# Move the per-node copies of sums and counts from VectorE to ScalarE, and read the window iota of the one-hot compare from PSUM

A Trainium2 kernel in raw Bass, reviewed for correctness before it was run.

## The reference

~~~python
import numpy as np
import jax
import jax.numpy as jnp
def _softmax(x, axis=-1):
    return jax.nn.softmax(x, axis=axis)
def _gelu(x):
    return jax.nn.gelu(x, approximate=True)
def _silu(x):
    return jax.nn.silu(x)
def _sigmoid(x):
    return jax.nn.sigmoid(x)
def _layernorm(x, axis=-1, eps=1e-05):
    m = jnp.mean(x, axis=axis, keepdims=True)
    v = jnp.var(x, axis=axis, keepdims=True)
    return (x - m) / jnp.sqrt(v + eps)
def _scatter_add(tgt, idx, src, axis=0):
    return tgt.at[idx].add(src)
def _segment_sum(src, seg, n):
    return jax.ops.segment_sum(src, seg, n)
kernel_name = 'mk_gnn_preln_d1_gnn_r8_69c336'
def setup_inputs(seed: int=0):
    np.random.seed(seed)
    _w = jnp.asarray
    def _rec_inputs():
        import jax
        import jax.numpy as jnp
        _gk = jax.random.key(seed)
        x = -0.0003713 + 1 * jax.random.normal(jax.random.fold_in(_gk, 1), (12500, 128), jnp.float32)
        _s = jax.random.randint(jax.random.fold_in(_gk, 2), (100000,), 0, 12500, jnp.int32)
        _d = jax.random.randint(jax.random.fold_in(_gk, 3), (100000,), 0, 12500, jnp.int32)
        _loop = jnp.arange(12500, dtype=jnp.int32)
        src = jnp.concatenate([_s, _d, _loop])
        dst = jnp.concatenate([_d, _s, _loop])
        _o = jnp.argsort(dst, stable=True)
        src = src[_o]
        dst = dst[_o]
        return (x, src, dst)
    x, src, dst = _rec_inputs()
    def _L0_gnn_setup():
        import jax, jax.numpy as jnp
        import numpy as np
        N = 12500
        E = 100000
        IN = 128
        OUT = 128
        def layer_norm(x, g, b, eps=1e-05):
            m = x.mean(-1, keepdims=True)
            v = jnp.mean((x - m) ** 2, axis=-1, keepdims=True)
            return (x - m) * jax.lax.rsqrt(v + eps) * g + b
        key = jax.random.key(seed)
        ks = jax.random.split(key, 8)
        s = 1.0 / np.sqrt(IN)
        x = jax.random.normal(ks[0], (N, IN), jnp.float32)
        edge_index = jax.random.randint(ks[1], (2, E), 0, N)
        batch = jnp.zeros((N,), jnp.int32)
        W1a = jax.random.normal(ks[2], (IN, IN), jnp.float32) * s
        W1b = jax.random.normal(ks[3], (IN, IN), jnp.float32) * s
        ln1_g = jnp.ones((IN,), jnp.float32)
        ln1_b = jnp.zeros((IN,), jnp.float32)
        ln2_g = jnp.ones((IN,), jnp.float32)
        ln2_b = jnp.zeros((IN,), jnp.float32)
        w = jnp.ones((IN,), jnp.float32)
        W2a = jax.random.normal(ks[4], (IN, 2 * IN), jnp.float32) * (1.0 / np.sqrt(2 * IN))
        W2b = jax.random.normal(ks[5], (OUT, IN), jnp.float32) * s
        return {'x': x, 'edge_index': edge_index, 'batch': batch, 'W1a': W1a, 'W1b': W1b, 'ln1_g': ln1_g, 'ln1_b': ln1_b, 'w': w, 'ln2_g': ln2_g, 'ln2_b': ln2_b, 'W2a': W2a, 'W2b': W2b}
    _L0_gnn_all = _L0_gnn_setup()
    _L0_gnn_in = {k: v for k, v in _L0_gnn_all.items() if k in ('W1a', 'W1b', 'ln1_g', 'ln1_b', 'w', 'ln2_g', 'ln2_b', 'W2a', 'W2b')}
    del _L0_gnn_all
    return {'x': x, 'src': src, 'dst': dst, 'L0_gnn_W1a': _L0_gnn_in['W1a'], 'L0_gnn_W1b': _L0_gnn_in['W1b'], 'L0_gnn_ln1_g': _L0_gnn_in['ln1_g'], 'L0_gnn_ln1_b': _L0_gnn_in['ln1_b'], 'L0_gnn_w': _L0_gnn_in['w'], 'L0_gnn_ln2_g': _L0_gnn_in['ln2_g'], 'L0_gnn_ln2_b': _L0_gnn_in['ln2_b'], 'L0_gnn_W2a': _L0_gnn_in['W2a'], 'L0_gnn_W2b': _L0_gnn_in['W2b']}
def reference(x, src, dst, L0_gnn_W1a, L0_gnn_W1b, L0_gnn_ln1_g, L0_gnn_ln1_b, L0_gnn_w, L0_gnn_ln2_g, L0_gnn_ln2_b, L0_gnn_W2a, L0_gnn_W2b):
    import jax
    import jax.numpy as jnp
    def _L0_gnn_ref(x, edge_index, batch, W1a, W1b, ln1_g, ln1_b, w, ln2_g, ln2_b, W2a, W2b):
        import jax, jax.numpy as jnp
        import numpy as np
        N = 12500
        E = 100000
        IN = 128
        OUT = 128
        def layer_norm(x, g, b, eps=1e-05):
            m = x.mean(-1, keepdims=True)
            v = jnp.mean((x - m) ** 2, axis=-1, keepdims=True)
            return (x - m) * jax.lax.rsqrt(v + eps) * g + b
        n = x.shape[0]
        row, col = (edge_index[0], edge_index[1])
        msg = x[row]
        msg = jax.nn.relu(msg @ W1a.T) @ W1b.T
        sums = jax.ops.segment_sum(msg, col, num_segments=n)
        cnt = jax.ops.segment_sum(jnp.ones((msg.shape[0], 1), msg.dtype), col, num_segments=n)
        agg = sums / jnp.maximum(cnt, 1.0)
        agg = layer_norm(agg, ln1_g, ln1_b)
        fx = layer_norm(x + (x - agg) * w, ln2_g, ln2_b)
        out = jnp.concatenate([fx, agg], axis=1)
        return jax.nn.relu(out @ W2a.T) @ W2b.T
    edge_index = jnp.stack([src, dst])
    batch0 = jnp.zeros((12500,), jnp.int32)
    h = jnp.maximum(_layernorm(x, axis=-1), 0.0)
    x = x + _L0_gnn_ref(h, edge_index, batch0, L0_gnn_W1a, L0_gnn_W1b, L0_gnn_ln1_g, L0_gnn_ln1_b, L0_gnn_w, L0_gnn_ln2_g, L0_gnn_ln2_b, L0_gnn_W2a, L0_gnn_W2b)
    return x
_drawn_inputs = setup_inputs
def setup_inputs(seed=0):
    import zlib
    import numpy as np
    out = dict(_drawn_inputs(seed))
    spreads = {'L0_gnn_ln1_g': (1.0, 0.2),
     'L0_gnn_ln1_b': (0.0, 0.1),
     'L0_gnn_w': (1.0, 0.2),
     'L0_gnn_ln2_g': (1.0, 0.2),
     'L0_gnn_ln2_b': (0.0, 0.1)}
    factors = {}
    for name, (base, spread) in spreads.items():
        noise = np.random.default_rng([zlib.crc32(name.encode()), seed]).standard_normal(out[name].shape)
        drawn = base * np.exp(spread * noise) if base else spread * noise
        out[name] = jnp.asarray(drawn.astype(out[name].dtype))
    for name, factor in factors.items():
        out[name] = (out[name] * factor).astype(out[name].dtype)
    return out
~~~

## The kernel before

This version passed the check below.

Parts that the change does not touch are left out, as marked.

~~~python
from contextlib import ExitStack
import concourse.bass as bass
from concourse import mybir
F32 = mybir.dt.float32
I32 = mybir.dt.int32
ALU = mybir.AluOpType
ACT = mybir.ActivationFunctionType
AX = mybir.AxisListType
ds = bass.ds
P = 128
EPS = 1e-5
WIN = 64
BATCH = 7
CHUNKS = ((0, 6), (6, 6), (12, 5))
def gnn_kernel(nc, x, src, dst, W1a, W1b, ln1_g, ln1_b, w, ln2_g, ln2_b, W2a, W2b, out):
    N, D = x.shape
    E, = src.shape
    NT = -(-N // P)
    NPAD = NT * P
    LAST = N - (NT - 1) * P
    ET = -(-E // P)
    TPG = sum(n for _, n in CHUNKS)
    NG = -(-ET // TPG)
    NC = len(CHUNKS)
    EB = -(-ET // P)
    NB = NT // BATCH
    FULL = E // P
    TAIL = E - FULL * P
    LASTK = ET - (NG - 1) * TPG
    RAW = TPG - 1
    NR = NG - 1
    NR0 = 9
    ACC = max(NPAD, N + WIN)
# ... lines 34 to 37 left out
    table = nc.dram_tensor("messages", [NPAD, D], F32, kind="Internal").ap()
    with ExitStack() as ctx:
        def sb(name, shape, dt=F32):
            return ctx.enter_context(nc.sbuf_tensor(name, shape, dt))
        def sem(name):
            return ctx.enter_context(nc.semaphore(name))
# ... lines 44 to 77 left out
        ones = sb("ones", [P, P])
        win = sb("win", [P, WIN])
        eps = sb("eps", [P, 1])
        w_nat = early(acc, 5 * EB * P, 5, P)
        w_T = sb("w_T", [P, 5, P])
        vec = sb("vec", [P, 5])
# ... lines 84 to 99 left out
        hT = sb("hT", [P, 2, P])
        sum_now = sb("sum_now", [P, 2, P])
        cnt_now = sb("cnt_now", [1, 2, P])
        st2 = sb("st2", [P, 2, 6])
        mv2 = sb("mv2", [P, 2, 2])
# ... lines 105 to 117 left out
        drow = e_h[0:1, :].bitcast(I32)
        gT = e_hT
        ps = ctx.enter_context(nc.psum_tensor("ps", [P, 8, 512], F32))
        flat = ps[:, :, :].rearrange("p b c -> p (b c)")
        psT = [flat[:, 0:BATCH * P], flat[:, 1024:1024 + BATCH * P]]
        psR = [flat[:, 2048:2048 + BATCH * P], flat[:, 3072:3072 + BATCH * P]]
        psS = [ps[:, q, 0:NC * WIN] for q in range(2)]
        psC = [ps[0:1, q, 256:256 + NC * WIN] for q in range(2)]
        pEh, pEr = ps[:, 2, 0:P], ps[:, 2, 128:256]
        pSum, pY, pOut = ([ps[:, bank, a:a + P] for bank in (3, 4, 0, 2)] for a in (0, 128, 256))
        pCnt = [ps[:, bank, 384:385] for bank in (3, 4, 0, 2)]
        pH, pZ1, pZ2, pHid = ([ps[:, bank, a:a + P] for bank in (5, 6, 5, 7)] for a in (0, 128, 256, 384))
        def bank(t, q):
            return q + 2 if late(t) else q
        src_pad, dst_pad, x_pad = sem("src_pad"), sem("dst_pad"), sem("x_pad")
        src_in, dst_in = sem("src_in"), sem("dst_in")
        w_in, vec_in = sem("w_in"), sem("vec_in")
        ident_zero, consts = sem("ident_zero"), sem("consts")
        src_cast, dst_cast = sem("src_cast"), sem("dst_cast")
        src_turned, dst_turned = sem("src_turned"), sem("dst_turned")
        idx_set, dst_set = sem("idx_set"), sem("dst_set")
        base_sent = sem("base_sent")
        prep = sem("prep")
        bad_set, bad_summed, flag_set = sem("bad_set"), sem("bad_summed"), sem("flag_set")
        w_turned, w_set = sem("w_turned"), sem("w_set")
        vec_set, diag_set = sem("vec_set"), sem("diag_set")
        acc_zero = sem("acc_zero")
        x_in = [sem("x_in0"), sem("x_in1")]
        m_stats, m_joined, m_var, m_std, m_rstd, m_norm = (sem(n) for n in ("m_stats", "m_joined", "m_var", "m_std", "m_rstd", "m_norm"))
        m_h, m_hT, m_hTs, m_r, m_relu = (sem(n) for n in ("m_h", "m_hT", "m_hTs", "m_r", "m_relu"))
        r_out = [sem("r_out0"), sem("r_out1")]
        idx_ready = sem("idx_ready")
        got = [[sem(f"got{q}_{k}") for k in range(TPG)] for q in range(2)]
        gathers_begun = sem("gathers_begun")
        hot_made = sem("hot_made")
        hot_ready = sem("hot_ready")
        group_used = sem("group_used")
        sums_done, cnts_done = sem("sums_done"), sem("cnts_done")
        xn_in = [sem("xn_in0"), sem("xn_in1")]
        first_in, x_src_in, x_last_in = sem("first_in"), sem("x_src_in"), sem("x_last_in")
        e_var, e_std, e_rstd, e_norm, e_hs, e_turned, e_copied, e_made, e_msg = (
            sem(n) for n in ("e_var", "e_std", "e_rstd", "e_norm", "e_hs", "e_turned", "e_copied", "e_made", "e_msg"))
        u_h, u_hT, u_hTs = sem("u_h"), sem("u_hT"), sem("u_hTs")
        u_sums = sem("u_sums")
        u_raw, u_small, u_var, u_std, u_scale, u_z1, u_z1T, u_aT, u_y = (
            sem(n) for n in ("u_raw", "u_small", "u_var", "u_std", "u_scale", "u_z1", "u_z1T", "u_aT", "u_y"))
        u_var2, u_std2, u_scale2, u_z2, u_z2T, u_fT, u_hid, u_hids, u_o, u_res = (
            sem(n) for n in ("u_var2", "u_std2", "u_scale2", "u_z2", "u_z2T", "u_fT", "u_hid", "u_hids", "u_o", "u_res"))
        res_out = [sem("res_out0"), sem("res_out1")]
        g_idx, g_row, g_got, g_turned, g_copied, g_sum, g_cnt = (
            sem(n) for n in ("g_idx", "g_row", "g_got", "g_turned", "g_copied", "g_sum", "g_cnt"))
        vectors = (ln1_g, ln1_b, w, ln2_g, ln2_b)
        weights = (W1a, W1b, W2b, W2a[:, 0:D], W2a[:, D:2 * D])
# ... lines 171 to 173 left out
        def _(sp):
            sp.dma_start(idx_first[:, :], src[0:NR0 * TPG * P].rearrange("(g k p) -> p g k", k=TPG, p=P)[:, :, RAW],
                         allow_slow_non_contiguous=True).then_inc(first_in, 16)
            def load_edges(a, raw, pad, came):
# ... lines 178 to 205 left out
            AHEAD = 4
# ... lines 207 to 225 left out
            def load_tile(t, q):
                sp.dma_start(xn[:, q, :], x[ds(t * P, P), :]).then_inc(xn_in[q], 16)
            def store_tile(t, q, last=False):
                rows = LAST if last else P
                sp.wait_ge(u_res, t + 1)
                sp.dma_start(out[ds(t * P, rows), :], res[0:rows, q, :]).then_inc(res_out[q], 16)
            sp.wait_ge(flag_set, 1)
            flag = sp.value_load(flag_i[0:1, 0:1], min_val=0, max_val=1)
            with sp.If(flag != 0):
                sp.dma_start(drow[:, :], dst[0:P].rearrange("(o e) -> o e", o=1)).then_inc(g_row, 16)
                with sp.Fori(1, FULL) as j:
                    sp.wait_ge(g_sum, j)
                    sp.dma_start(drow[:, :], dst[ds(j * P, P)].rearrange("(o e) -> o e", o=1)).then_inc(g_row, 16)
                sp.wait_ge(g_sum, FULL)
                sp.dma_start(drow[:, 0:TAIL], dst[FULL * P:E].rearrange("(o e) -> o e", o=1)).then_inc(g_row, 16)
            load_tile(0, 0)
# ... lines 242 to 308 left out
        def _(pe):
            pe.wait_ge(consts, 5)
            pe.wait_ge(src_cast, 1)
            def turn_edges(f, turned):
                for b in range(EB):
                    last = nc.tensor.transpose(flat[:, b * P:(b + 1) * P], f[:, b, :], ident[:, :])
                last.then_inc(turned, 1)
            turn_edges(src_f, src_turned)
            pe.wait_ge(w_in, 16 * len(weights))
            for k in range(len(weights)):
                last = nc.tensor.transpose(flat[:, 2048 + k * P:2048 + (k + 1) * P], w_nat[:, k, :], ident[:, :])
            last.then_inc(w_turned, 1)
            pe.wait_ge(idx_set, 1)
            pe.wait_ge(w_set, 1)
            def turn_h(i, q):
# ... lines 324 to 327 left out
                for k in range(BATCH):
                    last = nc.tensor.transpose(psT[q][:, k * P:(k + 1) * P], hb[:, q, k, :], ident[:, :])
                last.then_inc(m_hT, 1)
            def multiply_h(i, q):
                b = 2 * i + q
# ... lines 333 to 335 left out
                for k in range(BATCH):
                    last = nc.tensor.matmul(psR[q][:, k * P:(k + 1) * P], hTb[:, q, k * P:(k + 1) * P], W1aT,
                                            start=True, stop=True)
                last.then_inc(m_r, 1)
            for q in range(2):
                turn_h(0, q)
# ... lines 342 to 350 left out
            for c, (first, _) in enumerate(CHUNKS):
                last = nc.tensor.matmul(ps[:, 6, c * NG:(c + 1) * NG], ones[0:1, :],
                                        key[0:1, first:NG * TPG:TPG], start=True, stop=True)
            last.then_inc(base_sent, 1)
            pe.wait_ge(bad_set, 1)
            nc.tensor.matmul(ps[0:1, 7, 0:1], ones[:, 0:1], bad[:, 3:4], start=True, stop=True).then_inc(bad_summed, 1)
            pe.wait_ge(diag_set, 2)
            pe.wait_ge(flag_set, 1)
            def sums(t, q):
                pe.wait_ge(u_sums, 2 * t + 2)
                nc.tensor.matmul(pSum[bank(t, q)], sum_now[:, q, :], W1bT, start=True, stop=True)
                nc.tensor.matmul(pCnt[bank(t, q)], cnt_now[:, q, :], ones[0:1, 0:1], start=True, stop=True).then_inc(u_raw, 1)
            def turn_node_h(t, q):
                pe.wait_ge(u_h, t + 1)
# ... lines 365 to 391 left out
            raw_steps = {12: turn_raw, 15: multiply_raw}
            def group(i, q, first=False, nodes=1, tiles=TPG, plan=None):
                g = 2 * i + q
                pe.wait_ge(hot_ready, g + 1)
                if not first:
                    pe.wait_ge(sums_done, NC * (g - 1))
                    pe.wait_ge(cnts_done, NC * (g - 1))
                for c, (k0, n) in enumerate(CHUNKS):
                    for k in range(k0, min(k0 + n, tiles)):
# ... lines 401 to 434 left out
            with pe.Else():
                def turn_tile(j, first):
                    pe.wait_ge(g_got, 16 * (j + 1))
                    if not first:
                        pe.wait_ge(g_copied, j)
                    nc.tensor.transpose(ps[:, 0, 0:P], gat[:, 0, 0, :], ident[:, :]).then_inc(g_turned, 1)
                turn_tile(0, True)
                with pe.Fori(1, ET) as j:
# ... lines 443 to 451 left out
        def _(act):
            act.wait_ge(consts, 5)
            def std(i, q):
                b = 2 * i + q
                act.wait_ge(m_var, b + 1)
                nc.scalar.activation(sd1[:, q, :], var1[:, q, :], ACT.Sqrt, bias=eps[:, 0:1]).then_inc(m_std, 1)
            def normalise(i, q):
                b = 2 * i + q
                act.wait_ge(m_norm, b + 1)
                if not (isinstance(i, int) and b < 2):
                    act.wait_ge(m_hT, b - 1)
                for k in range(BATCH):
                    t = b * BATCH + k
                    last = nc.scalar.activation(hb[:, q, k, :], cnt_rows[:, ds(t * D, D)], ACT.Relu,
                                                scale=rs_all[:, ds(t, 1)], bias=nm_all[:, ds(t, 1)])
                last.then_inc(m_h, 1)
            def relu(i, q):
                b = 2 * i + q
                act.wait_ge(m_r, b + 1)
                if not (isinstance(i, int) and b < 2):
                    act.wait_ge(r_out[q], 16 * i)
                nc.scalar.activation(rb[:, q, :, :].rearrange("p t d -> p (t d)"), psR[q], ACT.Relu).then_inc(m_relu, 1)
            std(0, 0)
# ... lines 475 to 478 left out
            for q in range(2):
                normalise(1, q)
                std(1 + q, 1 - q)
                relu(0, q)
            with act.Fori(2, NB // 2 - 1) as i:
                for q in range(2):
                    normalise(i, q)
                    std(i + q, 1 - q)
                    relu(i - 1, q)
            i = NB // 2 - 1
            normalise(i, 0)
            std(i, 1)
            relu(i - 1, 0)
            normalise(i, 1)
            relu(i - 1, 1)
            relu(i, 0)
            relu(i, 1)
            def node_h(t, q, i):
                if late(t):
                    act.wait_ge(x_last_in, 32)
                else:
                    act.wait_ge(xn_in[q], 16 * (i + 1))
                nc.scalar.activation(hn[:, q, :], x_of(t, q), ACT.Relu, scale=rs_all[:, ds(t, 1)],
                                     bias=nm_all[:, ds(t, 1)]).then_inc(u_h, 1)
            def keep_node_h(t, q, i):
                act.wait_ge(u_hT, t + 1)
                nc.scalar.copy(hT[:, q, :], pH[bank(t, q)]).then_inc(u_hTs, 1)
            def std_sum(t, q, i):
                act.wait_ge(u_small, 3 * t + 3)
                nc.scalar.activation(small[:, q, 3:4], small[:, q, 2:3], ACT.Sqrt).then_inc(u_std, 1)
            def scale_agg(t, q, i):
                act.wait_ge(u_z1T, t + 1)
                nc.scalar.activation(aT[:, q, :], pZ1[bank(t, q)], ACT.Identity, scale=vec[:, 0:1],
                                     bias=vec[:, 1:2]).then_inc(u_aT, 1)
            def std_mix(t, q, i):
                act.wait_ge(u_var2, t + 1)
                nc.scalar.activation(small[:, q, 5:6], mv3[:, q, 1:2], ACT.Sqrt, bias=eps[:, 0:1]).then_inc(u_std2, 1)
            def scale_fx(t, q, i):
                act.wait_ge(u_z2T, t + 1)
                nc.scalar.activation(fT[:, q, :], pZ2[bank(t, q)], ACT.Identity, scale=vec[:, 3:4],
                                     bias=vec[:, 4:5]).then_inc(u_fT, 1)
            def relu_hidden(t, q, i):
                act.wait_ge(u_hid, t + 1)
                nc.scalar.activation(hid[:, q, :], pHid[bank(t, q)], ACT.Relu).then_inc(u_hids, 1)
            def raw_std(g):
                act.wait_ge(e_var, g + 1)
                nc.scalar.activation(e_sc[:, 0:1], e_mv[:, 1:2], ACT.Sqrt, bias=eps[:, 0:1]).then_inc(e_std, 1)
            def raw_h(g):
                act.wait_ge(e_norm, g + 1)
                nc.scalar.activation(e_h[:, :], x_src[:, ds(g, 1), :].rearrange("p o d -> p (o d)"), ACT.Relu,
                                     scale=e_sc[:, 1:2], bias=e_sc[:, 2:3]).then_inc(e_hs, 1)
            def raw_keep(g):
                act.wait_ge(e_turned, g + 1)
                nc.scalar.copy(e_hT[:, :], pEh).then_inc(e_copied, 1)
            def raw_relu(g, q, first):
                act.wait_ge(e_made, g + 1)
                if not first:
                    act.wait_ge(group_used, g - 1)
                nc.scalar.activation(gat[:, q, RAW, :], pEr, ACT.Relu).then_inc(e_msg, 1)
            update = (node_h, std_sum, keep_node_h, scale_agg, std_mix, scale_fx, relu_hidden)
            def group(i, q, nodes=1, raws=1):
                g = 2 * i + q
                node = (g - 3, 1 - q, i - 2 + q)
                if nodes:
                    for f in update:
                        f(*node)
                if raws:
                    raw_std(g + 1)
                    raw_h(g + 1)
                    raw_keep(g + 1)
                    raw_relu(g + 1, 1 - q, False)
            act.wait_ge(vec_in, 16 * len(vectors))
            act.wait_ge(flag_set, 1)
            flag = act.value_load(flag_i[0:1, 0:1], min_val=0, max_val=1)
            with act.If(flag == 0):
                raw_std(0)
                raw_h(0)
                raw_keep(0)
                raw_relu(0, 0, True)
                raw_std(1)
                raw_h(1)
                raw_keep(1)
                raw_relu(1, 1, True)
                group(0, 1, nodes=0)
                group(1, 0, nodes=0)
                group(1, 1)
                with act.Fori(2, NG // 2 - 1) as i:
                    for q in range(2):
                        group(i, q)
                group(NG // 2 - 1, 0, raws=0)
                n4, n3, n2, n1 = ((NT - n, n % 2, (NT - n) // 2) for n in (4, 3, 2, 1))
                for f, n in ((node_h, n4), (std_sum, n4), (keep_node_h, n4), (scale_agg, n4),
                             (node_h, n3), (std_mix, n4), (keep_node_h, n3), (scale_fx, n4), (std_sum, n3),
                             (scale_agg, n3), (relu_hidden, n4), (node_h, n2), (node_h, n1), (keep_node_h, n2),
                             (std_mix, n3), (std_sum, n2), (keep_node_h, n1), (std_sum, n1), (scale_fx, n3),
                             (scale_agg, n2), (relu_hidden, n3), (scale_agg, n1), (std_mix, n2), (std_mix, n1),
                             (scale_fx, n2), (scale_fx, n1), (relu_hidden, n2), (relu_hidden, n1)):
                    f(*n)
            with act.Else():
                with act.Fori(0, NT // 2 - 1) as i:
                    for q in range(2):
                        for f in update:
                            f(2 * i + q, q, i)
                for q in range(2):
                    for f in update:
                        f(NT - 2 + q, q, NT // 2 - 1)
        @block.vector
        def _(dve):
            nc.vector.memset(ones[:, :], 1.0).then_inc(consts, 1)
            nc.vector.memset(eps[:, :], EPS).then_inc(consts, 1)
            nc.vector.memset(dst_raw[:, EB - 1, :], N).then_inc(dst_pad, 1)
            nc.vector.memset(idx[:, EB * P:], 0)
            nc.vector.memset(key[:, EB * P:NG * TPG], float(N))
            nc.vector.memset(key[:, NG * TPG:], 0.0)
            dve.wait_ge(src_in, 48)
            nc.vector.tensor_copy(src_f[:, :, :], src_raw[:, :, :]).then_inc(src_cast, 1)
# ... lines 595 to 599 left out
            def find_keys():
# ... lines 601 to 603 left out
                nc.vector.tensor_copy(base_b[:, :, :].rearrange("p g c -> p c g"),
                                      ps[:, 6, 0:NC * NG].rearrange("p (c g) -> p c g", c=NC)).then_inc(prep, 1)
                dve.wait_ge(prep, 1)
                dve.wait_ge(dst_set, 1)
                nc.vector.tensor_copy(base_i[:, :], base_b[0:1, :, :].rearrange("p g c -> p (g c)")).then_inc(prep, 1)
                by_group = key[:, 0:NG * TPG].rearrange("p (g k) -> p g k", k=TPG)
                for c, (k0, n) in enumerate(CHUNKS):
                    nc.vector.tensor_tensor(by_group[:, :, k0:k0 + n], by_group[:, :, k0:k0 + n],
                                            base_b[:, :, c:c + 1].broadcast_to([P, NG, n]), ALU.subtract).then_inc(prep, 1)
                nc.vector.tensor_tensor(slack[:, :, :], base_b[:, :, :],
                                        least[:, :].unsqueeze(2).broadcast_to([P, NG, NC]), ALU.subtract).then_inc(prep, 1)
                dve.wait_ge(prep, 6)
                nc.vector.tensor_reduce(bad[:, 0:1], key[:, 0:NG * TPG], AX.X, ALU.max).then_inc(prep, 1)
                nc.vector.tensor_reduce(bad[:, 1:2], key[:, 0:NG * TPG], AX.X, ALU.min).then_inc(prep, 1)
                nc.vector.tensor_reduce(bad[:, 2:3], slack[:, :, :], AX.XY, ALU.min).then_inc(prep, 1)
                dve.wait_ge(prep, 9)
                nc.vector.tensor_scalar(bad[:, 3:4], bad[:, 0:1], float(WIN), None, ALU.is_ge).then_inc(prep, 1)
                for m in (1, 2):
                    dve.wait_ge(prep, 9 + m)
                    last = nc.vector.scalar_tensor_tensor(out=bad[:, 3:4], in0=bad[:, m:m + 1], scalar=0.0,
                                                          in1=bad[:, 3:4], op0=ALU.is_lt, op1=ALU.add)
                    last.then_inc(prep if m == 1 else bad_set, 1)
                dve.wait_ge(bad_summed, 1)
                nc.vector.tensor_scalar(flag_i[:, :], ps[0:1, 7, 0:1], 1.0, None, ALU.min).then_inc(flag_set, 1)
            def set_diagonals():
                dve.wait_ge(vec_in, 16 * len(vectors))
                dve.wait_ge(consts, 5)
                nc.vector.tensor_scalar(vec2[:, 0:1], vec[:, 2:3], 1.0, None, ALU.add).then_inc(vec_set, 1)
                nc.vector.tensor_scalar(vec2[:, 1:2], vec[:, 2:3], -1.0, None, ALU.mult).then_inc(vec_set, 1)
                dve.wait_ge(vec_set, 2)
                nc.vector.tensor_scalar(diag_h[:, :], ident[:, :], vec2[:, 0:1], None, ALU.mult).then_inc(diag_set, 1)
                nc.vector.tensor_scalar(diag_a[:, :], ident[:, :], vec2[:, 1:2], None, ALU.mult).then_inc(diag_set, 1)
            def spreads(i, q, extra=0):
                b = 2 * i + q
                dve.wait_ge(x_in[q], 16 * (i + 1) + extra)
                for k in range(BATCH):
                    last = nc.vector.bn_stats(st1[:, q, k, :], cnt_rows[:, ds((b * BATCH + k) * D, D)])
                last.then_inc(m_stats, 1)
                dve.wait_ge(m_stats, b + 1)
                ev, od = st1[:, q, :, 0:3], st1[:, q, :, 3:6]
# ... lines 644 to 652 left out
            def scales(i, q):
                b = 2 * i + q
                dve.wait_ge(m_std, b + 1)
                nc.vector.reciprocal(rs_all[:, ds(b * BATCH, BATCH)], sd1[:, q, :]).then_inc(m_rstd, 1)
                dve.wait_ge(m_rstd, b + 1)
                nc.vector.scalar_tensor_tensor(out=nm_all[:, ds(b * BATCH, BATCH)], in0=mean2[:, q, :], scalar=-0.5,
                                               in1=rs_all[:, ds(b * BATCH, BATCH)],
                                               op0=ALU.mult, op1=ALU.mult).then_inc(m_norm, 1)
            def keep_h(i, q):
# ... lines 662 to 687 left out
            set_diagonals()
            find_keys()
            def ready_indices(i, q, first=False):
                g = 2 * i + q
                if not first:
                    dve.wait_ge(group_used, g - 1)
                nc.vector.tensor_copy(idx_now[:, q, :], idx[:, ds(g * TPG, TPG)]).then_inc(idx_ready, 1)
            def ready_hot(i, q):
                g = 2 * i + q
                nc.vector.tensor_tensor(hot[:, q, :, :], win[:, :].unsqueeze(1).broadcast_to([P, TPG, WIN]),
                                        key[:, ds(g * TPG, TPG)].unsqueeze(2).broadcast_to([P, TPG, WIN]),
                                        ALU.is_equal).then_inc(hot_made, 1)
            def ready_counts(i, q):
                dve.wait_ge(hot_made, 2 * i + q + 1)
                for c, (k0, n) in enumerate(CHUNKS):
                    last = nc.vector.tensor_reduce(hot_sum[:, q, c, :], hot[:, q, k0:k0 + n, :].rearrange("p k w -> p w k"),
                                                   AX.X, ALU.add)
                last.then_inc(hot_ready, 1)
            def ready_group(i, q, first):
                ready_indices(i, q, first)
                ready_hot(i, q)
                ready_counts(i, q)
            def load_bases(i, q, chunks=NC):
                return [dve.value_load(base_i[0:1, ds((2 * i + q) * NC + c, 1)], min_val=0, max_val=N)
                        for c in range(chunks)]
            def add_group(i, q, bases):
                g = 2 * i + q
                dve.wait_ge(group_used, g + 1)
                for c, at in enumerate(bases):
                    dve.wait_ge(sums_done, g * NC + c)
                    nc.vector.tensor_tensor(acc[:, ds(at, WIN)], acc[:, ds(at, WIN)],
                                            psS[q][:, c * WIN:(c + 1) * WIN], ALU.add).then_inc(sums_done, 1)
                    dve.wait_ge(cnts_done, g * NC + c)
                    nc.vector.tensor_tensor(cnt[:, ds(at, WIN)], cnt[:, ds(at, WIN)],
                                            psC[q][:, c * WIN:(c + 1) * WIN], ALU.add).then_inc(cnts_done, 1)
            def raw_stats(g):
                nc.vector.bn_stats(e_st[:, :], x_src[:, ds(g, 1), :].rearrange("p o d -> p (o d)"))
                dve.drain()
                nc.vector.bn_aggr(e_mv[:, :], e_st[:, :]).then_inc(e_var, 1)
                dve.wait_ge(e_std, g + 1)
                nc.vector.reciprocal(e_sc[:, 1:2], e_sc[:, 0:1]).then_inc(e_rstd, 1)
                dve.wait_ge(e_var, g + 1)
                dve.wait_ge(e_rstd, g + 1)
                nc.vector.scalar_tensor_tensor(out=e_sc[:, 2:3], in0=e_mv[:, 0:1], scalar=-1.0, in1=e_sc[:, 1:2],
                                               op0=ALU.mult, op1=ALU.mult).then_inc(e_norm, 1)
            def take_sums(t, q, i):
                nc.vector.tensor_copy(sum_now[:, q, :], acc[:, ds(t * P, P)]).then_inc(u_sums, 1)
                nc.vector.tensor_copy(cnt_now[:, q, :], cnt[:, ds(t * P, P)]).then_inc(u_sums, 1)
            def agg_stats(t, q, i):
                dve.wait_ge(u_raw, t + 1)
                nc.vector.bn_stats(st2[:, q, :], pSum[bank(t, q)])
                nc.vector.tensor_scalar(small[:, q, 0:1], pCnt[bank(t, q)], 1.0, None, ALU.max).then_inc(u_small, 1)
                dve.wait_ge(u_small, 3 * t + 1)
                nc.vector.scalar_tensor_tensor(out=small[:, q, 1:2], in0=small[:, q, 0:1], scalar=EPS,
                                               in1=small[:, q, 0:1], op0=ALU.mult, op1=ALU.mult).then_inc(u_small, 1)
                dve.drain()
                nc.vector.bn_aggr(mv2[:, q, :], st2[:, q, :]).then_inc(u_var, 1)
                dve.wait_ge(u_small, 3 * t + 2)
                dve.wait_ge(u_var, t + 1)
                nc.vector.tensor_tensor(small[:, q, 2:3], small[:, q, 1:2], mv2[:, q, 1:2], ALU.add).then_inc(u_small, 1)
            def agg_norm(t, q, i):
                dve.wait_ge(u_std, t + 1)
                nc.vector.reciprocal(small[:, q, 4:5], small[:, q, 3:4]).then_inc(u_scale, 1)
                dve.wait_ge(u_scale, t + 1)
                nc.vector.tensor_scalar(z1[:, q, :], pSum[bank(t, q)], mv2[:, q, 0:1], small[:, q, 4:5],
                                        ALU.subtract, ALU.mult).then_inc(u_z1, 1)
            def mix_stats(t, q, i):
                dve.wait_ge(u_y, t + 1)
                nc.vector.bn_stats(st3[:, q, :], pY[bank(t, q)])
                dve.drain()
                nc.vector.bn_aggr(mv3[:, q, :], st3[:, q, :]).then_inc(u_var2, 1)
            def mix_norm(t, q, i):
                dve.wait_ge(u_std2, t + 1)
                nc.vector.reciprocal(small[:, q, 6:7], small[:, q, 5:6]).then_inc(u_scale2, 1)
                dve.wait_ge(u_scale2, t + 1)
                dve.wait_ge(u_var2, t + 1)
                nc.vector.tensor_scalar(z2[:, q, :], pY[bank(t, q)], mv3[:, q, 0:1], small[:, q, 6:7],
                                        ALU.subtract, ALU.mult).then_inc(u_z2, 1)
            def residual(t, q, i):
                dve.wait_ge(u_o, t + 1)
                if late(t):
                    dve.wait_ge(x_last_in, 32)
                    dve.wait_ge(res_out[q], 16 * i)
                else:
                    dve.wait_ge(xn_in[q], 16 * (i + 1))
                nc.vector.tensor_tensor(res[:, q, :], pOut[bank(t, q)], x_of(t, q), ALU.add).then_inc(u_res, 1)
            update = (take_sums, agg_stats, agg_norm, mix_stats, mix_norm, residual)
            dve.wait_ge(flag_set, 1)
            flag = dve.value_load(flag_i[0:1, 0:1], min_val=0, max_val=1)
            for q in range(2):
                dve.wait_ge(r_out[q], 16 * (NB // 2))
            with dve.If(flag == 0):
                ready_group(0, 0, True)
                ready_group(0, 1, True)
                nc.vector.memset(acc[:, :], 0.0).then_inc(acc_zero, 1)
                dve.wait_ge(x_src_in, 16 * NR)
                raw_stats(0)
                raw_stats(1)
                nc.vector.memset(cnt[:, :], 0.0).then_inc(acc_zero, 1)
                dve.wait_ge(acc_zero, 2)
                add_group(0, 0, load_bases(0, 0))
                ready_group(1, 0, False)
                raw_stats(2)
                add_group(0, 1, load_bases(0, 1))
                ready_group(1, 1, False)
                raw_stats(3)
                dve.wait_ge(sums_done, NC * 2)
                dve.wait_ge(cnts_done, NC * 2)
                take_sums(0, 0, 0)
                def body(i, q):
                    g = 2 * i + q
                    node = (g - 3, 1 - q, i - 2 + q)
                    bases = load_bases(i - 1 + q, 1 - q)
                    ready_indices(i + q, 1 - q)
                    agg_stats(*node)
                    agg_norm(*node)
                    ready_hot(i + q, 1 - q)
                    mix_stats(*node)
                    mix_norm(*node)
                    if not (isinstance(g, int) and g + 1 >= NR):
                        raw_stats(g + 1)
                    add_group(i - 1 + q, 1 - q, bases)
                    ready_counts(i + q, 1 - q)
                    residual(*node)
                    dve.wait_ge(sums_done, NC * g)
                    dve.wait_ge(cnts_done, NC * g)
                    take_sums(g - 2, q, i - 1)
                body(1, 1)
                with dve.Fori(2, NG // 2 - 1) as i:
                    for q in range(2):
                        body(i, q)
                body(NG // 2 - 1, 0)
                n4, n3, n2, n1 = ((NT - n, n % 2, (NT - n) // 2) for n in (4, 3, 2, 1))
                chunks = sum(k0 < LASTK for k0, _ in CHUNKS)
                agg_stats(*n4)
                bases = load_bases(NG // 2 - 1, 0)
                agg_norm(*n4)
                add_group(NG // 2 - 1, 0, bases)
                dve.wait_ge(sums_done, NC * (NG - 1))
                dve.wait_ge(cnts_done, NC * (NG - 1))
                take_sums(*n3)
                mix_stats(*n4)
                bases = load_bases(NG // 2 - 1, 1, chunks)
                mix_norm(*n4)
                agg_stats(*n3)
                agg_norm(*n3)
                add_group(NG // 2 - 1, 1, bases)
                last = NC * (NG - 1) + chunks
                dve.wait_ge(sums_done, last)
                dve.wait_ge(cnts_done, last)
                take_sums(*n2)
                take_sums(*n1)
                residual(*n4)
                mix_stats(*n3)
                agg_stats(*n2)
                mix_norm(*n3)
                agg_stats(*n1)
                agg_norm(*n2)
                agg_norm(*n1)
                mix_stats(*n2)
                residual(*n3)
                mix_norm(*n2)
                mix_stats(*n1)
                mix_norm(*n1)
                residual(*n2)
                residual(*n1)
            with dve.Else():
                nc.vector.memset(acc[:, :], 0.0).then_inc(acc_zero, 1)
                nc.vector.memset(cnt[:, :], 0.0).then_inc(acc_zero, 1)
                dve.wait_ge(acc_zero, 2)
                def add_edges(j, n):
                    dve.wait_ge(g_row, 16 * (j + 1))
                    dve.wait_ge(g_turned, j + 1)
                    nc.vector.tensor_copy(gT[:, :], ps[:, 0, 0:P]).then_inc(g_copied, 1)
                    dve.drain()
                    with dve.Fori(0, n) as e:
                        at = dve.value_load(drow[0:1, ds(e, 1)], min_val=0, max_val=N - 1)
                        nc.vector.tensor_tensor(acc[:, ds(at, 1)], acc[:, ds(at, 1)], gT[:, ds(e, 1)], ALU.add)
                        nc.vector.tensor_tensor(cnt[:, ds(at, 1)], cnt[:, ds(at, 1)], ones[0:1, 0:1], ALU.add)
                        dve.drain()
                    dve.drain().then_inc(g_sum, 1)
                with dve.Fori(0, FULL) as j:
                    nc.vector.tensor_copy(idx_now[:, 0, 0:1], idx[:, ds(j, 1)]).then_inc(g_idx, 1)
                    add_edges(j, P)
                nc.vector.tensor_copy(idx_now[:, 0, 0:1], idx[:, FULL:FULL + 1]).then_inc(g_idx, 1)
                add_edges(FULL, TAIL)
                dve.wait_ge(g_sum, ET)
                with dve.Fori(0, NT // 2 - 1) as i:
                    for q in range(2):
                        for f in update:
                            f(2 * i + q, q, i)
                for q in range(2):
                    for f in update:
                        f(NT - 2 + q, q, NT // 2 - 1)
_INS = ['x', 'src', 'dst', 'L0_gnn_W1a', 'L0_gnn_W1b', 'L0_gnn_ln1_g', 'L0_gnn_ln1_b', 'L0_gnn_w', 'L0_gnn_ln2_g',
        'L0_gnn_ln2_b', 'L0_gnn_W2a', 'L0_gnn_W2b']
def kernel(**inputs):
# ... lines 885 to 890 left out
    for name in _INS:
        a = _np.ascontiguousarray(inputs[name])
        arrays[f"in_{name}_dram"] = a
        args.append(nc.dram_tensor(f"in_{name}_dram", a.shape, _mybir.dt.from_np(a.dtype), kind="ExternalInput").ap())
    out = nc.dram_tensor("out_0_dram", inputs['x'].shape, _mybir.dt.float32, kind="ExternalOutput").ap()
# ... lines 896 to 899 left out
~~~

## The change

VectorE is the busiest engine in the main loop, so the two `take_sums` copies per node tile move to ScalarE, which now waits on `sums_done` and `cnts_done` itself. In steady state they sit between `raw_h` and `raw_keep`, where ScalarE would otherwise wait for a transpose. The window iota is also copied once into a spare strip of PSUM bank 7, so that `ready_hot` has only one SBUF input and no longer holds the port pair shared with GpSimd while gathers are being issued.

~~~diff
--- before.py
+++ after.py
@@ -123,8 +123,9 @@
         psR = [flat[:, 2048:2048 + BATCH * P], flat[:, 3072:3072 + BATCH * P]]
         psS = [ps[:, q, 0:NC * WIN] for q in range(2)]
         psC = [ps[0:1, q, 256:256 + NC * WIN] for q in range(2)]
         pEh, pEr = ps[:, 2, 0:P], ps[:, 2, 128:256]
+        pWin = ps[:, 7, 512 - WIN:512]
         pSum, pY, pOut = ([ps[:, bank, a:a + P] for bank in (3, 4, 0, 2)] for a in (0, 128, 256))
         pCnt = [ps[:, bank, 384:385] for bank in (3, 4, 0, 2)]
         pH, pZ1, pZ2, pHid = ([ps[:, bank, a:a + P] for bank in (5, 6, 5, 7)] for a in (0, 128, 256, 384))
         def bank(t, q):
@@ -137,8 +138,9 @@
         src_turned, dst_turned = sem("src_turned"), sem("dst_turned")
         idx_set, dst_set = sem("idx_set"), sem("dst_set")
         base_sent = sem("base_sent")
         prep = sem("prep")
+        win_set = sem("win_set")
         bad_set, bad_summed, flag_set = sem("bad_set"), sem("bad_summed"), sem("flag_set")
         w_turned, w_set = sem("w_turned"), sem("w_set")
         vec_set, diag_set = sem("vec_set"), sem("diag_set")
         acc_zero = sem("acc_zero")
@@ -492,8 +494,16 @@
             normalise(i, 1)
             relu(i - 1, 1)
             relu(i, 0)
             relu(i, 1)
+            def take_sums(t, q, i):
+                nc.scalar.copy(sum_now[:, q, :], acc[:, ds(t * P, P)]).then_inc(u_sums, 1)
+                nc.scalar.copy(cnt_now[:, q, :], cnt[:, ds(t * P, P)]).then_inc(u_sums, 1)
+            def take_after(added, *nodes):
+                act.wait_ge(sums_done, added)
+                act.wait_ge(cnts_done, added)
+                for node in nodes:
+                    take_sums(*node)
             def node_h(t, q, i):
                 if late(t):
                     act.wait_ge(x_last_in, 32)
                 else:
@@ -535,17 +545,20 @@
                 if not first:
                     act.wait_ge(group_used, g - 1)
                 nc.scalar.activation(gat[:, q, RAW, :], pEr, ACT.Relu).then_inc(e_msg, 1)
             update = (node_h, std_sum, keep_node_h, scale_agg, std_mix, scale_fx, relu_hidden)
-            def group(i, q, nodes=1, raws=1):
+            def group(i, q, nodes=1, raws=1, take=1):
                 g = 2 * i + q
                 node = (g - 3, 1 - q, i - 2 + q)
                 if nodes:
                     for f in update:
                         f(*node)
                 if raws:
                     raw_std(g + 1)
                     raw_h(g + 1)
+                if take:
+                    take_after(NC * g, (g - 2, q, i - 1))
+                if raws:
                     raw_keep(g + 1)
                     raw_relu(g + 1, 1 - q, False)
             act.wait_ge(vec_in, 16 * len(vectors))
             act.wait_ge(flag_set, 1)
@@ -558,30 +571,36 @@
                 raw_std(1)
                 raw_h(1)
                 raw_keep(1)
                 raw_relu(1, 1, True)
-                group(0, 1, nodes=0)
+                group(0, 1, nodes=0, take=0)
                 group(1, 0, nodes=0)
                 group(1, 1)
                 with act.Fori(2, NG // 2 - 1) as i:
                     for q in range(2):
                         group(i, q)
                 group(NG // 2 - 1, 0, raws=0)
                 n4, n3, n2, n1 = ((NT - n, n % 2, (NT - n) // 2) for n in (4, 3, 2, 1))
-                for f, n in ((node_h, n4), (std_sum, n4), (keep_node_h, n4), (scale_agg, n4),
-                             (node_h, n3), (std_mix, n4), (keep_node_h, n3), (scale_fx, n4), (std_sum, n3),
-                             (scale_agg, n3), (relu_hidden, n4), (node_h, n2), (node_h, n1), (keep_node_h, n2),
-                             (std_mix, n3), (std_sum, n2), (keep_node_h, n1), (std_sum, n1), (scale_fx, n3),
+                for f in (node_h, std_sum, keep_node_h, scale_agg):
+                    f(*n4)
+                node_h(*n3)
+                take_after(NC * (NG - 1), n3)
+                for f, n in ((std_mix, n4), (keep_node_h, n3), (scale_fx, n4), (std_sum, n3), (scale_agg, n3),
+                             (relu_hidden, n4), (node_h, n2), (node_h, n1), (keep_node_h, n2)):
+                    f(*n)
+                take_after(NC * (NG - 1) + sum(k0 < LASTK for k0, _ in CHUNKS), n2, n1)
+                for f, n in ((std_mix, n3), (std_sum, n2), (keep_node_h, n1), (std_sum, n1), (scale_fx, n3),
                              (scale_agg, n2), (relu_hidden, n3), (scale_agg, n1), (std_mix, n2), (std_mix, n1),
                              (scale_fx, n2), (scale_fx, n1), (relu_hidden, n2), (relu_hidden, n1)):
                     f(*n)
             with act.Else():
+                act.wait_ge(g_sum, ET)
                 with act.Fori(0, NT // 2 - 1) as i:
                     for q in range(2):
-                        for f in update:
+                        for f in (take_sums,) + update:
                             f(2 * i + q, q, i)
                 for q in range(2):
-                    for f in update:
+                    for f in (take_sums,) + update:
                         f(NT - 2 + q, q, NT // 2 - 1)
         @block.vector
         def _(dve):
             nc.vector.memset(ones[:, :], 1.0).then_inc(consts, 1)
@@ -622,8 +641,9 @@
                     dve.wait_ge(prep, 9 + m)
                     last = nc.vector.scalar_tensor_tensor(out=bad[:, 3:4], in0=bad[:, m:m + 1], scalar=0.0,
                                                           in1=bad[:, 3:4], op0=ALU.is_lt, op1=ALU.add)
                     last.then_inc(prep if m == 1 else bad_set, 1)
+                nc.vector.tensor_copy(pWin, win[:, :]).then_inc(win_set, 1)
                 dve.wait_ge(bad_summed, 1)
                 nc.vector.tensor_scalar(flag_i[:, :], ps[0:1, 7, 0:1], 1.0, None, ALU.min).then_inc(flag_set, 1)
             def set_diagonals():
                 dve.wait_ge(vec_in, 16 * len(vectors))
@@ -693,9 +713,9 @@
                     dve.wait_ge(group_used, g - 1)
                 nc.vector.tensor_copy(idx_now[:, q, :], idx[:, ds(g * TPG, TPG)]).then_inc(idx_ready, 1)
             def ready_hot(i, q):
                 g = 2 * i + q
-                nc.vector.tensor_tensor(hot[:, q, :, :], win[:, :].unsqueeze(1).broadcast_to([P, TPG, WIN]),
+                nc.vector.tensor_tensor(hot[:, q, :, :], pWin.unsqueeze(1).broadcast_to([P, TPG, WIN]),
                                         key[:, ds(g * TPG, TPG)].unsqueeze(2).broadcast_to([P, TPG, WIN]),
                                         ALU.is_equal).then_inc(hot_made, 1)
             def ready_counts(i, q):
                 dve.wait_ge(hot_made, 2 * i + q + 1)
@@ -729,11 +749,8 @@
                 dve.wait_ge(e_var, g + 1)
                 dve.wait_ge(e_rstd, g + 1)
                 nc.vector.scalar_tensor_tensor(out=e_sc[:, 2:3], in0=e_mv[:, 0:1], scalar=-1.0, in1=e_sc[:, 1:2],
                                                op0=ALU.mult, op1=ALU.mult).then_inc(e_norm, 1)
-            def take_sums(t, q, i):
-                nc.vector.tensor_copy(sum_now[:, q, :], acc[:, ds(t * P, P)]).then_inc(u_sums, 1)
-                nc.vector.tensor_copy(cnt_now[:, q, :], cnt[:, ds(t * P, P)]).then_inc(u_sums, 1)
             def agg_stats(t, q, i):
                 dve.wait_ge(u_raw, t + 1)
                 nc.vector.bn_stats(st2[:, q, :], pSum[bank(t, q)])
                 nc.vector.tensor_scalar(small[:, q, 0:1], pCnt[bank(t, q)], 1.0, None, ALU.max).then_inc(u_small, 1)
@@ -770,14 +787,15 @@
                     dve.wait_ge(res_out[q], 16 * i)
                 else:
                     dve.wait_ge(xn_in[q], 16 * (i + 1))
                 nc.vector.tensor_tensor(res[:, q, :], pOut[bank(t, q)], x_of(t, q), ALU.add).then_inc(u_res, 1)
-            update = (take_sums, agg_stats, agg_norm, mix_stats, mix_norm, residual)
+            update = (agg_stats, agg_norm, mix_stats, mix_norm, residual)
             dve.wait_ge(flag_set, 1)
             flag = dve.value_load(flag_i[0:1, 0:1], min_val=0, max_val=1)
             for q in range(2):
                 dve.wait_ge(r_out[q], 16 * (NB // 2))
             with dve.If(flag == 0):
+                dve.wait_ge(win_set, 1)
                 ready_group(0, 0, True)
                 ready_group(0, 1, True)
                 nc.vector.memset(acc[:, :], 0.0).then_inc(acc_zero, 1)
                 dve.wait_ge(x_src_in, 16 * NR)
@@ -790,11 +808,8 @@
                 raw_stats(2)
                 add_group(0, 1, load_bases(0, 1))
                 ready_group(1, 1, False)
                 raw_stats(3)
-                dve.wait_ge(sums_done, NC * 2)
-                dve.wait_ge(cnts_done, NC * 2)
-                take_sums(0, 0, 0)
                 def body(i, q):
                     g = 2 * i + q
                     node = (g - 3, 1 - q, i - 2 + q)
                     bases = load_bases(i - 1 + q, 1 - q)
@@ -808,11 +823,8 @@
                         raw_stats(g + 1)
                     add_group(i - 1 + q, 1 - q, bases)
                     ready_counts(i + q, 1 - q)
                     residual(*node)
-                    dve.wait_ge(sums_done, NC * g)
-                    dve.wait_ge(cnts_done, NC * g)
-                    take_sums(g - 2, q, i - 1)
                 body(1, 1)
                 with dve.Fori(2, NG // 2 - 1) as i:
                     for q in range(2):
                         body(i, q)
@@ -822,22 +834,14 @@
                 agg_stats(*n4)
                 bases = load_bases(NG // 2 - 1, 0)
                 agg_norm(*n4)
                 add_group(NG // 2 - 1, 0, bases)
-                dve.wait_ge(sums_done, NC * (NG - 1))
-                dve.wait_ge(cnts_done, NC * (NG - 1))
-                take_sums(*n3)
                 mix_stats(*n4)
                 bases = load_bases(NG // 2 - 1, 1, chunks)
                 mix_norm(*n4)
                 agg_stats(*n3)
                 agg_norm(*n3)
                 add_group(NG // 2 - 1, 1, bases)
-                last = NC * (NG - 1) + chunks
-                dve.wait_ge(sums_done, last)
-                dve.wait_ge(cnts_done, last)
-                take_sums(*n2)
-                take_sums(*n1)
                 residual(*n4)
                 mix_stats(*n3)
                 agg_stats(*n2)
                 mix_norm(*n3)
@@ -870,9 +874,8 @@
                     nc.vector.tensor_copy(idx_now[:, 0, 0:1], idx[:, ds(j, 1)]).then_inc(g_idx, 1)
                     add_edges(j, P)
                 nc.vector.tensor_copy(idx_now[:, 0, 0:1], idx[:, FULL:FULL + 1]).then_inc(g_idx, 1)
                 add_edges(FULL, TAIL)
-                dve.wait_ge(g_sum, ET)
                 with dve.Fori(0, NT // 2 - 1) as i:
                     for q in range(2):
                         for f in update:
                             f(2 * i + q, q, i)
~~~

## The check

The check is the build for the chip, then a run in the instruction-level simulator with its race detector on. The run must end, and the outputs must be finite and agree with the reference within bounds. The ways it can end:

A. it passes
B. a data race: two accesses to the same memory (SBUF, PSUM or DRAM) that nothing orders, a PSUM bank conflict among them
C. a semaphore race: a wait that different increments can meet, or an increment or clear that is not ordered with a wait and can change what the wait sees
D. deadlock or hang: instructions wait on each other for ever, whether the build finds the cycle, the simulator stops, or the run times out
E. NaN or inf turns up in an output or on the way
F. wrong values: finite, but they differ from the reference by more than the check allows
G. a read of memory that was never written or still holds another tile's data, or an access out of bounds
H. the build refuses the kernel: no space, an operand or instruction that the hardware rules do not allow, or a check of the builder such as low-precision accumulation
I. the chip stops the program with an error

## The review, before the run

Sizes: N=12500 and E=212500 give NT=98, ET=1661, NG=98, LASTK=12, so two chunks in the last group.

**`acc` and `cnt` (VectorE writes, ScalarE now reads).** `take_after(NC * g, (g - 2, q, i - 1))` runs after groups 0..g-1 are added. The next writer, `add_group` of group g, follows `agg_stats(g-2)` on VectorE. That waits `u_raw`, which PE raises only after `u_sums`. Reads and writes are therefore ordered both ways, even if dynamic offsets were treated as the whole tensor. The memsets are covered because VectorE waits `acc_zero` before the first add.

**`sum_now` and `cnt_now` reuse.** Tile g-2 overwrites the slot of tile g-4. ScalarE has already passed `std_sum(g-3)`, whose `u_small` follows VectorE's wait on `u_raw` for g-3, and PE is in order. In the tail, `std_sum(n4)` and `std_sum(n3)` precede the take of n2 and n1. Safe.

**Banks 3 and 4.** PE's `sums(t)` waits only on `u_sums`, which used to imply VectorE's progress. ScalarE takes g-2 after `relu_hidden(g-3)`, which depends on `mix_norm(g-3)`, and that follows `residual(g-4)` on VectorE. For n3, `std_sum(n4)` implies `residual(93)` is done. Safe.

**Counts.** `u_sums` still rises by two per tile, in tile order, from one engine. Takes cover tile 0 at g=2 up to tile 94 at g=96, then n3 at 3·97=291, then n2 and n1 at 293. VectorE raises `sums_done` to exactly 293. The Else branch waits `g_sum` for ET before its takes.

**Deadlock.** In steady state, `take_after` needs `add_group(g-1)`. That follows `raw_stats(g+1)` and needs only PE's finished group g-1, so `raw_keep` is delayed but not blocked. In the tail, `keep_node_h(n2)` precedes the take of n2. This is sound only if PE runs `turn_node_h(n2)` before `sums(n2)`, and PE's tail is among the omitted lines. The order looks natural, but some risk remains.

**`pWin`, bytes.** It occupies bank 7, columns 448:512. `psR[1]` ends at column 384 of that bank. The late `pHid` covers 384:512 of bank 7, but PE reaches it only after `node_h(n1)`. That follows the wait for 291 and so comes after the last `ready_hot`, whose completion `ready_counts` has awaited. `win` itself is covered by `consts` 5 in `set_diagonals`, and the later read by `dve.wait_ge(win_set, 1)`. No byte overlap is unordered.

**`pWin`, bank.** This deserves the least trust. The last `scalar_tensor_tensor` raises `bad_set`. VectorE then goes straight on to `nc.vector.tensor_copy(pWin, win[:, :])`, which writes bank 7 on partitions 0..127. The same `bad_set` releases PE's `nc.tensor.matmul(ps[0:1, 7, 0:1], ones[:, 0:1], bad[:, 3:4], ...)`, which writes bank 7, partition 0.

VectorE waits `bad_summed` only after issuing the copy, and PE does not wait `win_set`. So two engines write the same bank and quadrant with nothing ordering them, and both start from the same event. Disjoint columns do not help: the Trainium skill's page "PSUM — Partial Sum Buffer" says that engines collide per bank and 32-partition quadrant, and that the hardware does not arbitrate. Before the change, VectorE touched bank 7 here only after `bad_summed`. Moving the copy below that wait would order it.

**Operands and numerics.** The compare has one PSUM and one SBUF input, the copy writes fp32, and fp32 copies on ScalarE keep the values. `win_set` brings the visible semaphores to about 128.

Chances: A 0.19, B 0.68, C 0.02, D 0.06, E 0.005, F 0.015, G 0.01, H 0.015, I 0.005.

Forecast: B

## The result

The version failed with a data race.

~~~text
PsumBankConflict: PSUM bank conflict (core 0): PE WRITE(ps) and the earlier DVE WRITE(ps) both use PSUM bank 7, partitions 0-31, and nothing orders them: the earlier instruction is DVE instruction #238 and engine PE is only synchronized with DVE instructions through #237. Two engines may not access one 2048-byte PSUM bank within the same 32-partition quadrant at the same time, reads included and whether or not their bytes overlap (here partitions 0-127 on DVE and 0-0 on PE): the bank is one single-ported RAM per partition and the hardware does not arbitrate. On trn2 the NEFF runs to completion and NRT reports TRAINIUM_NC_ERROR_TYPE_PSUM_COLLISION (NRT_EXEC_COMPLETED_WITH_ERR, code 1004), a colliding read can return corrupted data and a colliding Activation or DVE write is mostly dropped; measured for every pairing of a PE write, an Activation read or write and a DVE read or write in one block, clean across quadrants and across banks. Order the two with a semaphore wait, or put them on different banks. (neuron-cc's scheduler fences such pairs, in a pass concourse does not run; Tile serializes the accesses to each PSUM bank.)
Prior Instruction I-2879 : DVE TensorCopy out=[dt.float32@ps_set+4032:[[4096, 128], [1, 64]]] in=[dt.float32@win_set:[[64, 128], [1, 64]]]  update:S[win_set]++1
Current Instruction I-1101 :  PE Matmult wait:S[bad_set]>=1 out=[dt.float32@ps_set+3584:[[4096, 1], [1, 1]]] in=[dt.float32@bad_set+3:[[4, 128], [1, 1]], dt.float32@ones_set:[[128, 128], [1, 1]]] start_tensor_calc=True stop_tensor_calc=True tile_size=(128, 32) tile_position=(0, 0)  update:S[bad_summed]++1
~~~

## The repair

A later version passed the same check. Against the failing version:

~~~diff
--- before.py
+++ after.py
@@ -636,20 +636,20 @@
                 nc.vector.tensor_reduce(bad[:, 1:2], key[:, 0:NG * TPG], AX.X, ALU.min).then_inc(prep, 1)
                 nc.vector.tensor_reduce(bad[:, 2:3], slack[:, :, :], AX.XY, ALU.min).then_inc(prep, 1)
                 dve.wait_ge(prep, 9)
                 nc.vector.tensor_scalar(bad[:, 3:4], bad[:, 0:1], float(WIN), None, ALU.is_ge).then_inc(prep, 1)
                 for m in (1, 2):
                     dve.wait_ge(prep, 9 + m)
                     last = nc.vector.scalar_tensor_tensor(out=bad[:, 3:4], in0=bad[:, m:m + 1], scalar=0.0,
                                                           in1=bad[:, 3:4], op0=ALU.is_lt, op1=ALU.add)
                     last.then_inc(prep if m == 1 else bad_set, 1)
+                dve.wait_ge(bad_summed, 1)
                 nc.vector.tensor_copy(pWin, win[:, :]).then_inc(win_set, 1)
-                dve.wait_ge(bad_summed, 1)
                 nc.vector.tensor_scalar(flag_i[:, :], ps[0:1, 7, 0:1], 1.0, None, ALU.min).then_inc(flag_set, 1)
             def set_diagonals():
                 dve.wait_ge(vec_in, 16 * len(vectors))
                 dve.wait_ge(consts, 5)
                 nc.vector.tensor_scalar(vec2[:, 0:1], vec[:, 2:3], 1.0, None, ALU.add).then_inc(vec_set, 1)
                 nc.vector.tensor_scalar(vec2[:, 1:2], vec[:, 2:3], -1.0, None, ALU.mult).then_inc(vec_set, 1)
                 dve.wait_ge(vec_set, 2)
                 nc.vector.tensor_scalar(diag_h[:, :], ident[:, :], vec2[:, 0:1], None, ALU.mult).then_inc(diag_set, 1)
                 nc.vector.tensor_scalar(diag_a[:, :], ident[:, :], vec2[:, 1:2], None, ALU.mult).then_inc(diag_set, 1)
~~~

## Why

The fault is where one new line stands in `find_keys`. `pWin = ps[:, 7, 512 - WIN:512]` is columns 448 to 511 of PSUM bank 7, on all 128 partitions. The message shows the same numbers: 7·512 + 448 = 4032 for the copy's output, and 7·512 = 3584 for the matmul's output `ps[0:1, 7, 0:1]`.

The order on VectorE in the failing version is as follows.

1. The second `scalar_tensor_tensor` of `for m in (1, 2)` raises `bad_set`.
2. `nc.vector.tensor_copy(pWin, win[:, :]).then_inc(win_set, 1)` writes bank 7.
3. `dve.wait_ge(bad_summed, 1)` waits for PE.
4. `tensor_scalar` reads `ps[0:1, 7, 0:1]` and raises `flag_set`.

PE runs `pe.wait_ge(bad_set, 1)` and then the matmul into `ps[0:1, 7, 0:1]`, which raises `bad_summed`. Its wait covers VectorE up to step 1 only. The copy of step 2 comes one instruction later and does not wait for that matmul.

That fits the message: the copy is "DVE instruction #238", and PE "is only synchronized with DVE instructions through #237". The print does not name #237; since the matmul carries `wait:S[bad_set]>=1`, it is taken to be the instruction that raises `bad_set`.

The bytes are disjoint, but that does not help. The rule goes by bank and 32-partition quadrant, and both writes touch bank 7, partitions 0-31.

The semaphore on the copy does not order this pair either. `win_set` is waited on only by VectorE, in `dve.wait_ge(win_set, 1)` before the first `ready_group`.

In the version before, VectorE's only access to bank 7 around this point was the read in `tensor_scalar`, which already stood behind `bad_summed`. The new line put a second access ahead of that wait.

The repair moves one line: `dve.wait_ge(bad_summed, 1)` now stands above the copy. The matmul itself raises `bad_summed`, so the copy starts only after the matmul's write is complete. In the other direction, PE's later wait `pe.wait_ge(flag_set, 1)` is met by `tensor_scalar`, which VectorE issues after the copy. PE's work after that wait therefore also comes after the copy.

This is a cure, since it adds the missing order between the two engines. It does not merely hide the pair from the checker.

Nothing else differs between the failing and the passing version. The moved `take_sums`, the `take_after` waits, the tail order on ScalarE, the dropped VectorE waits and the PSUM operand of `ready_hot` all pass as they were written.

The evidence does not settle the cost of holding the copy behind the matmul, nor whether the two changes save time. A PE wait on `win_set` before the matmul, or a strip in another bank, might also order or separate the pair; neither was run.

## On a chip

It can do harm on a chip: the message and the page "PSUM — Partial Sum Buffer" of the Trainium skill say that such a pair is not arbitrated, ends with status 1004, and mostly drops a colliding VectorE write. Here that could leave wrong window values in `pWin`, and so wrong one-hot tables; this follows from the code and was not run on a chip. It does harm only if the short matmul and the copy really overlap in time, which no run above shows.

## The review in hindsight

The review named the cause and the letter. The deciding step was to check `pWin` twice, once by bytes and once by bank. The byte check ended in "No byte overlap is unordered", which is true and would have cleared the line had it stopped there.

The bank check then asked which other engine touches bank 7 near the copy. It found the `bad` matmul at column 0 and placed the copy between the instruction that raises `bad_set` and `dve.wait_ge(bad_summed, 1)`. The sentence "VectorE waits `bad_summed` only after issuing the copy, and PE does not wait `win_set`" agrees with the tool's message that nothing orders the pair. The remedy it gave, "Moving the copy below that wait would order it", is the repair that passed.

Its clearances of the ScalarE move were borne out by the passing run, which left those lines unchanged. The hang it still feared from PE's tail order did not occur in that run.

## What to carry to other kernels

When a constant or scratch strip is put into spare columns of a PSUM bank, list every access to that bank by every engine and check order per bank and 32-partition quadrant; free columns alone do not show that the strip is safe. A new instruction placed between the one that signals another engine and the wait for its answer runs unordered against the work that the signal releases, unless something else orders the two. A semaphore on the new write gives no order to an engine that waits neither on it nor on something signalled after a wait on it, so a wait on the writer's own engine does not by itself order the other engine.
